# Retiming the per-block softmax-denominator work (sum, check, invert, spread, divide) and the fetch and projection gates in the attention stream loop

A Trainium2 kernel in Tile, reviewed for correctness before it was run.

## The reference

~~~python
import numpy as np
import jax
import jax.numpy as jnp
def _softmax(x, axis=-1):
    return jax.nn.softmax(x, axis=axis)
def _gelu(x):
    return jax.nn.gelu(x, approximate=True)
def _silu(x):
    return jax.nn.silu(x)
def _sigmoid(x):
    return jax.nn.sigmoid(x)
def _layernorm(x, axis=-1, eps=1e-5):
    m = jnp.mean(x, axis=axis, keepdims=True)
    v = jnp.var(x, axis=axis, keepdims=True)
    return (x - m) / jnp.sqrt(v + eps)
def _scatter_add(tgt, idx, src, axis=0):
    return tgt.at[idx].add(src)
def _segment_sum(src, seg, n):
    return jax.ops.segment_sum(src, seg, n)
kernel_name = 'mk_conv_seq_d1_conv_nchw512_3e84c6'
def setup_inputs(seed: int = 0):
    np.random.seed(seed)
    _w = jnp.asarray
    def _rec_inputs():
        import jax
        import jax.numpy as jnp
        _gk = jax.random.key(seed)
        x = -0.0001732 + 1 * jax.random.normal(jax.random.fold_in(_gk, 1), (4, 512, 48, 48), jnp.float32)
        return x
    x = _rec_inputs()
    def _L0_conv_setup():
        import math
        import jax, jax.numpy as jnp
        import numpy as np
        EPS = 1e-05
        NUM_GROUPS = 32
        def _group_norm(x, scale, bias):
            b, c, h, w = x.shape
            xr = x.reshape(b, NUM_GROUPS, c // NUM_GROUPS, h, w)
            mean = xr.mean(axis=(2, 3, 4), keepdims=True)
            var = xr.var(axis=(2, 3, 4), keepdims=True)
            xn = ((xr - mean) * jax.lax.rsqrt(var + EPS)).reshape(b, c, h, w)
            return xn * scale[None, :, None, None] + bias[None, :, None, None]
        key = jax.random.key(seed)
        ks = jax.random.split(key, 4)
        B, C, H, W = (4, 512, 48, 48)
        return {'x': jax.random.normal(ks[0], (B, C, H, W), dtype=jnp.float32), 'gn_scale': jnp.ones((C,), dtype=jnp.float32), 'gn_bias': jnp.zeros((C,), dtype=jnp.float32), 'qkv_w': jax.random.normal(ks[1], (3 * C, C), dtype=jnp.float32) * (1.0 / math.sqrt(C)), 'qkv_b': jnp.zeros((3 * C,), dtype=jnp.float32), 'proj_w': jax.random.normal(ks[2], (C, C), dtype=jnp.float32) * (1.0 / math.sqrt(C)), 'proj_b': jnp.zeros((C,), dtype=jnp.float32), 'num_heads': 8}
    _L0_conv_all = _L0_conv_setup()
    _L0_conv_in = {k: v for k, v in _L0_conv_all.items() if k in ('gn_scale', 'gn_bias', 'qkv_w', 'qkv_b', 'proj_w', 'proj_b', )}
    del _L0_conv_all
    return {
        "x": x,
        "L0_conv_gn_scale": _L0_conv_in["gn_scale"],
        "L0_conv_gn_bias": _L0_conv_in["gn_bias"],
        "L0_conv_qkv_w": _L0_conv_in["qkv_w"],
        "L0_conv_qkv_b": _L0_conv_in["qkv_b"],
        "L0_conv_proj_w": _L0_conv_in["proj_w"],
        "L0_conv_proj_b": _L0_conv_in["proj_b"],
    }
def reference(x, L0_conv_gn_scale, L0_conv_gn_bias, L0_conv_qkv_w, L0_conv_qkv_b, L0_conv_proj_w, L0_conv_proj_b):
    import jax
    import jax.numpy as jnp
    def _L0_conv_ref(x, gn_scale, gn_bias, qkv_w, qkv_b, proj_w, proj_b, num_heads):
        import math
        import jax, jax.numpy as jnp
        import numpy as np
        EPS = 1e-05
        NUM_GROUPS = 32
        def _group_norm(x, scale, bias):
            b, c, h, w = x.shape
            xr = x.reshape(b, NUM_GROUPS, c // NUM_GROUPS, h, w)
            mean = xr.mean(axis=(2, 3, 4), keepdims=True)
            var = xr.var(axis=(2, 3, 4), keepdims=True)
            xn = ((xr - mean) * jax.lax.rsqrt(var + EPS)).reshape(b, c, h, w)
            return xn * scale[None, :, None, None] + bias[None, :, None, None]
        b, c, hh, ww = x.shape
        t = hh * ww
        d = c // num_heads
        hn = _group_norm(x, gn_scale, gn_bias)
        qkv = jnp.einsum('oc,bchw->bohw', qkv_w, hn) + qkv_b[None, :, None, None]
        qkv = qkv.reshape(b, 3, num_heads, d, t).astype(jnp.float16)
        q, k, v = (qkv[:, 0], qkv[:, 1], qkv[:, 2])
        scale = jnp.asarray(1.0 / math.sqrt(math.sqrt(d)), dtype=jnp.float16)
        w = jnp.einsum('bhct,bhcs->bhts', q * scale, k * scale)
        w = jax.nn.softmax(w, axis=-1)
        a = jnp.einsum('bhts,bhcs->bhct', w, v).astype(jnp.float32)
        a = a.reshape(b, c, hh, ww)
        out = jnp.einsum('oc,bchw->bohw', proj_w, a) + proj_b[None, :, None, None]
        return x + out
    def _gn(v, G=32, eps=1e-5):
        B_, C_, H_, W_ = v.shape
        g = v.reshape(B_, G, C_ // G, H_, W_)
        m = jnp.mean(g, axis=(2, 3, 4), keepdims=True)
        s = jnp.var(g, axis=(2, 3, 4), keepdims=True)
        return ((g - m) / jnp.sqrt(s + eps)).reshape(v.shape)
    def _ln_c(v, eps=1e-6):
        m = jnp.mean(v, axis=1, keepdims=True)
        s = jnp.var(v, axis=1, keepdims=True)
        return (v - m) / jnp.sqrt(s + eps)
    def _ln_t(v, eps=1e-5):
        m = jnp.mean(v, axis=-1, keepdims=True)
        s = jnp.var(v, axis=-1, keepdims=True)
        return (v - m) / jnp.sqrt(s + eps)
    def _to_tokens(v):
        B_, C_, H_, W_ = v.shape
        return v.reshape(B_, C_, H_ * W_).transpose(0, 2, 1)
    def _from_tokens(t, like):
        B_, C_, H_, W_ = like.shape
        return t.transpose(0, 2, 1).reshape(B_, C_, H_, W_)
    x = _L0_conv_ref(x, L0_conv_gn_scale, L0_conv_gn_bias, L0_conv_qkv_w, L0_conv_qkv_b, L0_conv_proj_w, L0_conv_proj_b, 8)
    return x
~~~

## The kernel before

This version passed the check below.

Parts that the change does not touch are left out, as marked.

~~~python
import math
from collections import deque
from contextlib import ExitStack
import numpy as np
import concourse.bass as bass
import concourse.tile as tile
from concourse import mybir
from concourse._compat import with_exitstack
from concourse.masks import make_identity
F32 = mybir.dt.float32
F32R = mybir.dt.float32r
F16 = mybir.dt.float16
I32 = mybir.dt.int32
AF = mybir.ActivationFunctionType
ALU = mybir.AluOpType
AX = mybir.AxisListType
PSUM = bass.MemoryType.PSUM
DRAM = bass.MemoryType.DRAM
B, C, T = 4, 512, 48 * 48
HEADS, D = 8, 64
GROUP = C // 32
EPS = 1e-5
P = 128
NC = C // P
NPAIR = HEADS // 2
NG = B * NPAIR
NT = T // P
SCALE = float(np.float16(1.0 / math.sqrt(math.sqrt(D))))
BURST = 3
BEHIND = 2
LAG = 2
GTB = 384
GNB = T // GTB
GTPB = GTB // P
QB = 512
QBLOCKS = [(o, min(QB, T - o)) for o in range(0, T, QB)]
NQ = len(QBLOCKS)
SUM_MIN, SUM_MAX = 256.0, 60000.0
# ... lines 39 to 50 left out
):
    nc = tc.nc
    const = ctx.enter_context(tc.tile_pool(name="const", bufs=1))
    xpool = ctx.enter_context(tc.tile_pool(name="xpool", bufs=2))
    blkp = ctx.enter_context(tc.tile_pool(name="blkp", bufs=2))
    apool = ctx.enter_context(tc.tile_pool(name="apool", bufs=5))
    ppool = ctx.enter_context(tc.tile_pool(name="ppool", bufs=4))
    work = ctx.enter_context(tc.tile_pool(name="work", bufs=2))
    ps_s = ctx.enter_context(tc.tile_pool(name="ps_s", bufs=2, space=PSUM))
    ps_av = ctx.enter_context(tc.tile_pool(name="ps_av", bufs=1, space=PSUM))
    ps_m = ctx.enter_context(tc.tile_pool(name="ps_m", bufs=2, space=PSUM))
    ps_w = ctx.enter_context(tc.tile_pool(name="ps_w", bufs=1, space=PSUM))
    def load_x(b):
        chunks = []
        for c in range(NC):
            t = xpool.tile([P, T], F32, tag=f"x{c}", name=f"x_{b}_{c}")
# ... lines 67 to 72 left out
    gsc = const.tile([P, NC], F32, name="gsc")
    gbi = const.tile([P, NC], F32, name="gbi")
    bqkv = const.tile([P, 3 * NC], F32, name="bqkv")
    bproj = const.tile([P, NC], F32, name="bproj")
    wqkv = const.tile([P, NC, 3 * C], F32, name="wqkv")
    wproj = const.tile([P, NC, C], F32, name="wproj")
# ... lines 79 to 88 left out
    ident = const.tile([P, P], F16, name="ident")
    make_identity(nc, ident)
    gmat = const.tile([P, P // GROUP, GROUP], F32, name="gmat")
# ... lines 92 to 103 left out
    mhalf = const.tile([P, NC], F32, name="mhalf")
    nc.gpsimd.memset(mhalf, -0.5)
    bqk = const.tile([P, 2 * NC], F32, name="bqk")
    nc.vector.tensor_scalar(bqk, bqkv[:, : 2 * NC], SCALE, None, ALU.mult)
    kq = []
    for s in range(2):
        ke = const.tile([P, T], F16, name=f"ke{s}")
        ko = const.tile([P, T], F16, name=f"ko{s}")
        qe = const.tile([P, T], F16, name=f"qe{s}")
        qo = const.tile([P, T], F16, name=f"qo{s}")
        vv = const.tile([P, NT, 2, D + 1], F16, name=f"vv{s}")
# ... lines 115 to 121 left out
    for s in range(2):
        t = const.tile([P, GTB], F32, name=f"sums{s}")
# ... lines 124 to 126 left out
    def norm_items(b):
        mv = work.tile([P, NC, 2], F32, tag="mv", name=f"mv_{b}")
        items = []
        def chunk(c):
            st = work.tile([P, GNB, 6], F32, tag="st", name=f"st_{b}_{c}")
# ... lines 132 to 134 left out
        def finish():
            pm = ps_w.tile([P, NC], F32, tag="pw", name=f"gmean_{b}")
            nc.tensor.matmul(pm, gmat2, mv[:, :, 0], start=True, stop=True)
            mean = work.tile([P, NC], F32, tag="gmean", name=f"mean_{b}")
            nc.vector.tensor_copy(mean, pm)
            dev = work.tile([P, NC], F32, tag="gdev", name=f"dev_{b}")
            nc.vector.tensor_tensor(dev, mv[:, :, 0], mean, ALU.subtract)
            dev2 = work.tile([P, NC], F32, tag="gdev2", name=f"dev2_{b}")
            nc.vector.tensor_tensor(dev2, dev, dev, ALU.mult)
            var = work.tile([P, NC], F32, tag="gvar", name=f"var_{b}")
            nc.vector.tensor_tensor(var, mv[:, :, 1], dev2, ALU.add)
            pv = ps_w.tile([P, NC], F32, tag="pw", name=f"gvar_{b}")
            nc.tensor.matmul(pv, gmat2, var, start=True, stop=True)
            veps = work.tile([P, NC], F32, tag="veps", name=f"veps_{b}")
            nc.vector.tensor_scalar(veps, pv, EPS, None, ALU.add)
            rstd = work.tile([P, NC], F32, tag="rstd", name=f"rstd_{b}")
            nc.gpsimd.tensor_tensor(rstd, veps, mhalf, ALU.pow)
            ga = work.tile([P, NC], F32, tag="ga", name=f"ga_{b}")
            nc.vector.tensor_tensor(ga, rstd, gsc, ALU.mult)
            mga = work.tile([P, NC], F32, tag="mga", name=f"mga_{b}")
            nc.vector.tensor_tensor(mga, mean, ga, ALU.mult)
            gb = work.tile([P, NC], F32, tag="gb", name=f"gb_{b}")
# ... lines 157 to 162 left out
    def pair_items(g):
        b, pr = divmod(g, NPAIR)
        ke, ko, qe, qo, vv = kq[g % 2]
        hn, pw = {}, {}
        items = []
        def load_hn(key, j):
            t = blkp.tile([P, NC, GTB], F32, tag="blk", name=f"hn_{g}_{key}")
# ... lines 170 to 180 left out
        def mm(part, key, c, name):
            if c == 0:
                pw[name] = ps_w.tile([P, GTB], F32, tag="pw", name=f"{name}_{g}")
# ... lines 184 to 198 left out
        def put_qk(part, j, even, odd):
            def done(ps):
                col = part * NPAIR + pr
                for lo, t in ((0, even), (D, odd)):
                    nc.scalar.activation(
# ... lines 204 to 210 left out
        def put_v(j):
            def done(ps):
                vt = work.tile([P, GTB], F16, tag="vt", name=f"vt_{g}_{j}")
                col = 2 * NPAIR + pr
                nc.scalar.activation(vt, ps, AF.Identity, bias=bqkv[:, col : col + 1])
                pt = ps_w.tile([P, GTPB, 2, D], F16, tag="pw", name=f"vtr_{g}_{j}")
# ... lines 217 to 224 left out
        def max_tile(j, i, s, mx):
            t0 = (j * GTPB + i) * P
            for h, (q, k) in enumerate(((qe, ke), (qo, ko))):
                lo = h * D
                pm = ps_m.tile([P, GTB], F32, tag="pm", name=f"pm_{g}_{j}_{i}_{s}_{h}")
# ... lines 230 to 237 left out
        def put_max(j, mx):
            nm = work.tile([P, 2, GTPB], F32, tag="nm", name=f"nm_{g}_{j}")
            nc.vector.tensor_reduce(nm, mx, AX.X, ALU.max, negate=True)
            hl = work.tile([P, 2, GTPB, 2], F16, tag="hl", name=f"hl_{g}_{j}")
            nc.vector.tensor_copy(hl[:, :, :, 0], nm)
            nc.vector.tensor_tensor(hl[:, :, :, 1], nm, hl[:, :, :, 0], ALU.subtract)
            pt = ps_w.tile([P, GTB], F32, tag="pw", name=f"mt_{g}_{j}")
# ... lines 245 to 257 left out
        for j in range(GNB):
# ... lines 259 to 262 left out
            def new_mx(j=j, mx=mx):
                mx[0] = work.tile([P, 2, GTPB, GNB], F32, tag="mx", name=f"mx_{g}_{j}")
# ... lines 265 to 274 left out
    def proj_items(b, j):
        cols = bass.ts(j, GTB)
        at, pw = {}, {}
        def load():
            at[0] = blkp.tile([P, NC, GTB], F32, tag="blk", name=f"a32_{b}_{j}")
            for c in range(NC):
                nc.gpsimd.tensor_copy(at[0][:, c, :], atts[b * NPAIR + c][:, cols])
        def one(o, c):
            if c == 0:
                pw[o] = ps_w.tile([P, GTB], F32, tag="pw", name=f"pr_{b}_{j}_{o}")
# ... lines 285 to 302 left out
    def attend(g, items):
        ke, ko, qe, qo, vv = kq[g % 2]
        heads = ((ke, qe, D + 2), (ko, qo, P))
        att = apool.tile([P, T], F16, tag="att", name=f"att_{g}")
        atts[g] = att
        steps = [(j, h, s) for j in range(GNB) for h in range(2) for s in range(NT // 2)]
        total = sum(w for w, _ in items) or 1.0
        done, nxt = 0.0, 0
        pt, av, avs = {}, {}, {}
        def scores(k):
            j, h, s = steps[k]
            kk, qq, rows = heads[h]
            ps = ps_s.tile([P, 2, 512], F32, tag="ps", name=f"ps_{g}_{k}")
# ... lines 316 to 323 left out
            pt[k] = ppool.tile([P, 2, GTB], F16, tag="p", name=f"p_{g}_{k}")
            nc.scalar.activation(pt[k], ps[:, :, :GTB], AF.Exp)
        def values(k):
            j, h, s = steps[k]
            if s == 0:
                av[0] = ps_av.tile([D + 1, GTB], F32, tag="av", name=f"av_{g}_{j}_{h}")
# ... lines 330 to 340 left out
            if h == 0:
                avs[j] = work.tile([P, GTB], F32, tag="avs", bufs=3, name=f"avs_{g}_{j}")
# ... lines 343 to 345 left out
            nc.scalar.copy(sm[r : r + 1, :], av[0][D : D + 1, :])
            if h == 0 or j % 2 == 0:
                return
            inv = work.tile([P, GTB], F32, tag="inv", name=f"inv_{g}_{j}")
            nc.vector.reciprocal(inv[0:97, :], sm[0:97, :])
            for jj in (j - 1, j):
                r = 64 * (jj % 2)
                ib = work.tile([P, GTB], F32, tag="ib", name=f"ib_{g}_{jj}")
# ... lines 354 to 373 left out
    def merged(items, at_block):
        found = []
        for it in items:
            if it[0] == "block":
                found += at_block(it[1])
            else:
                found.append(it)
        return found
    nothing = lambda j: []
    for _, run in norm_items(0) + merged(pair_items(0), nothing):
        run()
    last = B * NPAIR - 1
    for g in range(last + 1):
        b, pr = divmod(g, NPAIR)
        items = []
        if pr == 1 and b + 1 < B:
# ... lines 390 to 414 left out
):
    nc = tc.nc
    RES = NC
    const = ctx.enter_context(tc.tile_pool(name="const", bufs=1))
    xpool = ctx.enter_context(tc.tile_pool(name="xpool", bufs=1))
    qkp = ctx.enter_context(tc.tile_pool(name="qkp", bufs=3))
    vpool = ctx.enter_context(tc.tile_pool(name="vpool", bufs=1))
    apool = ctx.enter_context(tc.tile_pool(name="apool", bufs=1))
    ppool = ctx.enter_context(tc.tile_pool(name="ppool", bufs=3))
    work = ctx.enter_context(tc.tile_pool(name="work", bufs=2))
    small = ctx.enter_context(tc.tile_pool(name="small", bufs=2))
    dram = ctx.enter_context(tc.tile_pool(name="dram", bufs=4, space=DRAM))
    ps_s = ctx.enter_context(tc.tile_pool(name="ps_s", bufs=3, space=PSUM))
    ps_av = ctx.enter_context(tc.tile_pool(name="ps_av", bufs=1, space=PSUM))
    ps_w = ctx.enter_context(tc.tile_pool(name="ps_w", bufs=1, space=PSUM))
    hn = {}
    SPARE = {(1, 2): lambda c: ("res", RES), (1, 3): lambda c: (f"a32_{c}", 1)}
    def load_x(b, j, c, engine):
        o, n = QBLOCKS[j]
        name = f"x_{b}_{c}_{j}"
        if (b, j) in SPARE:
            tag, bufs = SPARE[b, j](c)
            t = work.tile([P, n], F32, tag=tag, bufs=bufs, name=name)
        else:
            t = xpool.tile([P, n], F32, tag=f"x{c}_{j}", name=name)
# ... lines 440 to 444 left out
    gsc = const.tile([P, NC], F32, name="gsc")
    gbi = const.tile([P, NC], F32, name="gbi")
    bqkv = const.tile([P, 3 * NC], F32, name="bqkv")
    bproj = const.tile([P, NC], F32, name="bproj")
    wqkv = const.tile([P, NC, 3 * C], F32, name="wqkv")
# ... lines 450 to 458 left out
    for c in range(NC):
        for j in range(NQ):
            load_x(0, j, c, nc.scalar if c == 0 and j % 2 else nc.sync)
        if c == 0:
            load_w(1, slice(0, P), nc.scalar)
# ... lines 464 to 467 left out
    bv = const.tile([P, C], F32, name="bv")
    brow = dram.tile([1, C], F32, tag="brow", bufs=1, name="brow")
# ... lines 470 to 474 left out
    whi = const.tile([P, NC, C], F32R, name="whi")
    wlo = const.tile([P, NC, C], F32R, name="wlo")
    wproj = {}
    def load_wproj(c):
        wproj[c] = work.tile([P, C], F32, tag="res", bufs=RES, name=f"wproj_{c}")
# ... lines 480 to 486 left out
    mhalf = const.tile([P, 2], F32, name="mhalf")
    nc.gpsimd.memset(mhalf, -0.5)
    ones = const.tile([P, 1], F32, name="ones")
    nc.gpsimd.memset(ones, 1.0)
    ones16 = const.tile([P, D], F16, name="ones16")
    nc.gpsimd.memset(ones16, 1.0)
    fine = const.tile([P, 2 * QB // P], F32, name="fine")
    nc.gpsimd.memset(fine, 1.0)
    bq = const.tile([P, NC], F32, name="bq")
    bkq = const.tile([P, NC], F32, name="bkq")
# ... lines 497 to 500 left out
    def chain_bank(name):
        if alone[0]:
            return ps_s.tile([P, 2, QB], F32, tag="ps", name=name)[:, 0, :]
        last_bank[0] = ps_w.tile([P, QB], F32, tag="pw", name=name)
        return last_bank[0]
    def small_bank(name):
        return ps_w.tile([P, QB], F32, tag="pw", name=name)
    stat, coef, ab = {}, {}, {}
    ALL = range(NC)
    SQ = 32
    NGROUP = SQ // GROUP
    moments = const.tile([P, 3, SQ], F32, name="moments")
    nc.gpsimd.memset(moments, 1.0)
    def stats(b, j, c):
        if b not in stat:
            stat[b] = small.tile([P, NC, NQ, 6], F32, tag="st", bufs=1, name=f"st_{b}")
# ... lines 517 to 522 left out
    def small_tile(n, tag):
        return small.tile([P, n], F32, tag=tag, bufs=1, name=tag)
    def group_scale(b, chunks=ALL):
# ... lines 526 to 536 left out
        both = small_tile(SQ * 2, "both").rearrange("p (s c) -> p s c", s=2)
        spread = both.rearrange("p s (g j) -> p s g j", g=NGROUP)
        nc.vector.tensor_copy(
            spread[:, 0], grouped[:, :, 0:1].to_broadcast((P, NGROUP, GROUP))
        )
        coef[b, chunks[0]] = both, spread, rstd
    def coefficients(b, chunks=ALL):
        both, spread, rstd = coef.pop((b, chunks[0]))
        nc.vector.tensor_copy(
            spread[:, 1], rstd.unsqueeze(2).to_broadcast((P, NGROUP, GROUP))
        )
        cols = small_tile(SQ * 2, "cols").rearrange("p (s c) -> p s c", s=2)
        nc.vector.transpose(cols, both)
        cs = slice(chunks[0], chunks[-1] + 1)
        ga, mga, gb = (
            small.tile([P, NC], F32, tag=f"{n}{chunks[0] % 2}", name=f"{n}_{b}")[:, cs]
# ... lines 553 to 568 left out
    def piece(us, run, first=False, last=False, when=None):
        return [us, run, first, last, when, 0, NG]
    def chain_pieces(us, one, steps):
        def run(chunks):
# ... lines 573 to 579 left out
    HALVES = (range(NC // 2), range(NC // 2, NC))
    WHOLE = (range(NC),)
    qk, normed, now = {}, {}, [0]
    def qk_steps(g, part, j, bank=None):
        b, pr = divmod(g, NPAIR)
        o, n = QBLOCKS[j]
        pw = {0: bank}
        def one(c):
            if g not in qk:
                qk[g] = [
                    qkp.tile([P, T], F16, tag=a, name=f"{a}_{g}") for a in ("q", "k")
# ... lines 591 to 602 left out
            def evacuate():
                col = part * NPAIR + pr
                nc.vector.tensor_scalar(
                    qk[g][part][:, o : o + n],
# ... lines 607 to 617 left out
    def qk_chain(g, part, j):
        n = QBLOCKS[j][1]
        steps = qk_steps(g, part, j)
        return chain_pieces(n / 600.0, steps, HALVES if n == QB else WHOLE)
    HALF = QB // 2
    wino = []
    parts, weights, sent = {}, {}, {}
    pool_work = deque()
    def x_of(g, j, upper, second):
        b = g // NPAIR
        return [
            hn[b, 2 * upper + c, j][:, second * HALF : (second + 1) * HALF]
            for c in range(2)
        ]
    def w_of(g, part, upper):
        w0 = part * C + g % NPAIR * P
        return wqkv[:, 2 * upper : 2 * upper + 2, w0 : w0 + P]
    def weight_sums(g):
        a11, a12, a21, a22 = (w_of(g, part, up) for part in (0, 1) for up in (0, 1))
        s = [
            work.tile([P, 2, P], F32, tag=f"s{i}", bufs=1, name=f"s{i}_{g}")
# ... lines 639 to 645 left out
    def x_sums(k, which):
# ... lines 647 to 651 left out
        else:
            t = work.tile([P, 2, HALF], F32, tag=f"t{which}", name=f"t{which}_{g}_{j}")
            if which == 1:
                ins = b12, b11
            elif which == 3:
                ins = b22, b12
            else:
                ins = b22, [parts[k, 1][:, 0], parts[k, 1][:, 1]]
        for c in range(2):
            nc.gpsimd.tensor_tensor(t[:, c], ins[0][c], ins[1][c], ALU.subtract)
        parts[k, which] = t
    def free(k, which):
        if which == 0:
            return k == 0 or (k - 1, 3) in sent
        return k < 2 or (k - 2, {1: 3, 2: 4, 3: 2}[which]) in sent
    def is_normed(b, j):
        if b == 0:
            return None
        return lambda: all(normed.get((b, j, c), now[0]) < now[0] for c in ALL)
    def there(k):
        g, j = wino[k]
        b = g // NPAIR
        return b == 0 or all((b, j, c) in normed for c in ALL)
    def prepare(upto, count):
        while pool_work and count > 0:
            k, which = pool_work[0]
            if k > upto or not there(k) or not free(k, which):
                return
            pool_work.popleft()
            if which == 0:
                weight_sums(wino[k][0])
            else:
                x_sums(k, which)
            count -= 1
# ... lines 686 to 689 left out
    def temp(n, tag, name):
        return work.tile([P, n], F32, tag=tag, bufs=1, name=name)
# ... lines 692 to 703 left out
    def wino_pieces(g, js):
        b, pr = divmod(g, NPAIR)
        first = len(wino)
        for j in js:
            k = len(wino)
            if not wino or wino[-1][0] != g:
                pool_work.append((k, 0))
            wino.append((g, j))
# ... lines 712 to 719 left out
        def one(i, j):
            if g not in qk:
                qk[g] = [
                    qkp.tile([P, T], F16, tag=a, name=f"{a}_{g}") for a in ("q", "k")
# ... lines 724 to 772 left out
        us = QB / 300.0
        found = []
        for i, j in enumerate(js):
            for run in (one, two, three):
                p = piece(us, lambda run=run, i=i, j=j: run(i, j), True, True)
                p[4] = is_normed(b, j)
                found.append(p + [first + i])
        found.append(piece(us, four, True, True) + [first + 1])
        return found
    def small_pieces(g, j):
        n = QBLOCKS[j][1]
# ... lines 784 to 795 left out
        return [
            piece(us, lambda: one_part(0), True, False, is_normed(g // NPAIR, j)),
            piece(us, lambda: one_part(1), False, True),
        ]
    GROUPS = ((0, 1), (2, 3), (4,))
    def group_pieces(g, js):
        return wino_pieces(g, js) if len(js) == 2 else small_pieces(g, *js)
    vv = {}
    def v_chain(b, half, i):
        cols = bass.ts(half, C // 2)
        pw = {}
        def one(a):
            if a == 0:
                if i == 0:
                    vv[b, half] = vpool.tile(
# ... lines 811 to 835 left out
    atd, fetched, fetch_at = {}, {}, {}
    fetches, order = [], deque()
    proj_list = [
        (j, range(m, m + QB // n))
# ... lines 840 to 842 left out
    def rows_of(dram_tensor, b, j, chunks):
        o, n = QBLOCKS[j]
        found = dram_tensor[b, chunks[0] * P : (chunks[-1] + 1) * P, o : o + n]
        return found.rearrange("(m p) n -> p m n", p=P)
    def residual(b, j, chunks):
        n = QBLOCKS[j][1]
        if in_two(b, j):
            tag = f"x{chunks[0]}_{(j - NQ + 2) % 3}"
            xt = xpool.tile([P, QB], F32, tag=tag, name=f"r_{b}_{j}_{chunks[0]}")
        else:
            xt = work.tile(
# ... lines 854 to 862 left out
    def att32(b, j, pairs=range(NC)):
        o, n = QBLOCKS[j]
        for c in pairs:
            if left_over(b, j):
                t = xpool.tile([P, n], F32R, tag=f"x{c}_{j}", name=f"a32_{b}_{j}_{c}")
            else:
                t = work.tile(
                    [P, QB], F32R, tag=f"a32_{c}", bufs=1, name=f"a32_{b}_{j}_{c}"
                )
            at32[b, j, c] = t[:, :n]
            if b * NPAIR + c == NG - 1:
                source = atts[NG - 1][:, o : o + n]
            else:
                source = fetched[b, j][:, c, :n]
            nc.scalar.copy(at32[b, j, c], source)
        if pairs != LAST:
            next_fetch()
    def fetch(b, j):
        o, n = QBLOCKS[j]
        t = work.tile([P, NC, QB], F16, tag="attl", bufs=1, name=f"attl_{b}_{j}")
        pairs = NC - 1 if b == B - 1 else NC
        nc.sync.dma_start(
            t[:, :pairs, :n],
# ... lines 886 to 889 left out
    def next_fetch():
        if order:
            at, b, j = order.popleft()
            fetches.append((max(at, now[0] + 1), b, j))
    def is_fetched(b, j):
# ... lines 895 to 906 left out
    FIRST, LAST = range(NC - 1), range(NC - 1, NC)
    def proj_run(b, j, chunks, pairs=range(NC), bank=None):
# ... lines 909 to 915 left out
        def evacuate():
            if pairs == LAST:
                ps = bank[:, : len(chunks) * n].rearrange("p (m n) -> p m n", n=n)
                nc.vector.tensor_tensor(xt, ps, xt, ALU.add)
            else:
                for i, m in enumerate(chunks):
                    bias = bproj[:, m : m + 1]
# ... lines 923 to 937 left out
    def proj_pieces(b, j):
# ... lines 939 to 941 left out
        def begin():
            att32(b, j, LAST if in_two(b, j) else range(NC))
            if j == 0:
                ahead(0)
                ahead(1)
        pairs = LAST if in_two(b, j) else range(NC)
        chains = [
            proj_piece(b, j, chunks, pairs, lambda k=k: ahead(k + 2))
            for k, (jj, chunks) in enumerate(proj_list)
            if jj == j
        ]
        when = None if in_two(b, j) else is_fetched(b, j)
        return [piece(0.0, begin, when=when)], chains
    open_sums = set()
    av, acc, pts, avx, sums, rowd, ibs = {}, {}, {}, {}, {}, {}, {}
    stream = []
    for g in range(NG):
        for j, (o, n) in enumerate(QBLOCKS):
            count = NT * n // QB // BURST
            stream += [(g, j, k, k == count - 1) for k in range(count)]
    per_pair = len(stream) // NG
    per_batch = per_pair * NPAIR
    def scores(u):
        g, j, k, _ = u
# ... lines 966 to 968 left out
        pt = ppool.tile([P, BURST, 2, QB], F16, tag="p", name=f"p_{g}_{j}_{k}")
        for r in range(BURST):
            ps = ps_s.tile([P, 2, QB], F32, tag="ps", name=f"ps_{g}_{j}_{k}_{r}")
# ... lines 972 to 984 left out
    def values(u):
        g, j, k, last = u
        b, pr = divmod(g, NPAIR)
        o, n = QBLOCKS[j]
        per = QB // n
        pt = pts.pop(u)
        if k == 0:
            if j == 0 and g == NG - 1:
                atts[g] = apool.tile([P, T], F16, tag="att", name=f"att_{g}")
            av[0] = ps_av.tile([P, QB], F32, tag="av", name=f"av_{g}_{j}")
# ... lines 995 to 1006 left out
        if last and u is not stream[-1]:
            avx[g, j] = work.tile([P, QB], F32, tag="avx", name=f"avx_{g}_{j}")
            nc.scalar.copy(avx[g, j][:, :n], av[0][:, :n])
    def add(u):
        g, j, k, last = u
        pt = pts[u]
        if k == 0:
            acc[g, j] = [pt]
            return
        if j >= NQ - 2 and g == NG - 1 and (last or j == NQ - 1):
            acc[g, j].append(pt)
            return
        before = acc[g, j][0]
        if k == 1:
            acc[g, j] = [
                work.tile(
# ... lines 1023 to 1032 left out
    def add_up(g, j, bank=None, more=False):
# ... lines 1034 to 1036 left out
        if bank is None:
            sl = ps_av.tile([P, QB], F32, tag="av", name=f"sl_{g}_{j}")
# ... lines 1039 to 1058 left out
    def rows(g, j, sl):
        o, n = QBLOCKS[j]
        sx = work.tile([P, QB], F32, tag="rows", name=f"slx_{g}_{j}")
        nc.vector.tensor_copy(sx[:, :n], sl[:, :n])
        sm = small.tile([P, 2, QB // P], F32, tag="sums", name=f"sums_{g}_{j}")
# ... lines 1064 to 1067 left out
    def divide_here(g, j, source, products, engine):
        o, n = QBLOCKS[j]
        inv = work.tile([P, QB], F32, tag="rows", name=f"inv_{g}_{j}")
# ... lines 1071 to 1074 left out
    def check_sums(g, j):
# ... lines 1076 to 1078 left out
        for op, limit in ((ALU.is_ge, SUM_MIN), (ALU.is_le, SUM_MAX)):
            t = small.tile([P, 2, QB // P], F32, tag="in", name=f"in_{g}_{j}")
# ... lines 1081 to 1083 left out
    def invert(g, j):
        n = QBLOCKS[j][1]
        per = n // P
        inv = small.tile([P, 2, QB // P], F32, tag="inv", name=f"inv_{g}_{j}")
        nc.vector.reciprocal(inv[:, :, :per], sums[g, j][:, :, :per])
        row = dram.tile([2, QB], F32, tag="row", name=f"row_{g}_{j}")
# ... lines 1090 to 1093 left out
    def spread(g, j):
        n = QBLOCKS[j][1]
        row = rowd.pop((g, j))
        ib = work.tile([P, QB], F32, tag="rows", name=f"ib_{g}_{j}")
# ... lines 1098 to 1102 left out
    def divide(g, j):
        o, n = QBLOCKS[j]
        b, pr = divmod(g, NPAIR)
        if g == NG - 1:
            to = atts[g][:, o : o + n]
        else:
            to = work.tile([P, QB], F16, tag="att", name=f"att_{g}_{j}")[:, :n]
# ... lines 1110 to 1112 left out
        if g < NG - 1:
            if b not in atd:
                atd[b] = dram.tile([C, T], F16, tag="attd", bufs=2, name=f"attd_{b}")
            at = atd[b][pr * P : (pr + 1) * P, o : o + n]
            nc.gpsimd.dma_start(at, to)
    beside = []
    def put(pieces, after=0, need=NG):
        for p in pieces:
            p[5], p[6] = max(p[5], after), need
        beside.extend(pieces)
    def put_run(run, *args, when=None, after=0):
        put([piece(0.05, lambda: run(*args), when=when)], after)
    def reload(b, j):
        def run():
            load_block(b, j)
            n = now[0] + 3
            for c in range(NC):
                tasks.append((n, 0.65, lambda c=c: stats(b, j, c)))
            if j == NQ - 1:
                tasks.append((n, 0.65, lambda: aggregate(b)))
                tasks.append((n, 1.2, lambda: group_scale(b)))
                tasks.append((n, 0.9, lambda: coefficients(b)))
                for jj in range(NQ):
                    for c in range(NC):
                        run = lambda jj=jj, c=c: normalize(b, jj, c)
                        tasks.append((n, 0.55, run))
        loads.append((now[0] + 1, run))
    def normalize(b, j, c):
        norm(b, j, c)
        normed[b, j, c] = now[0]
    def do_tasks(room):
        while tasks and tasks[0][0] <= now[0] and room > 0:
            _, us, run = tasks.popleft()
            run()
            room -= us
    def put_qk(g, groups=GROUPS):
        for js in groups:
            put(group_pieces(g, js), (g - 2) * per_pair - 1, g)
    def put_v(b, half, tiles=range(0, NT, 2)):
        for i in tiles:
            g = b * NPAIR + 2 * half
            pieces = v_chain(b, half, i)
            last = (b, i * P // QB, NC - 1)
            if half == 0:
                pieces[0][4] = lambda last=last: normed.get(last, now[0]) < now[0]
            put(pieces, (g - 2) * per_pair + 1, g)
    ends = [i for i, u in enumerate(stream) if u[3]]
    projs = {(b, j): proj_pieces(b, j) for b in range(B) for j in range(NQ)}
    def ready(b, j):
        if b < B - 1:
            return BEHIND + 9
        return BEHIND + (4 if j == NQ - 3 else 5)
    def put_convert(b, j):
        end = ends[((b + 1) * NPAIR - 1) * NQ + j]
        put(projs[b, j][0], end + ready(b, j))
    def put_proj(b, j, ahead=None):
        end = ends[((b + 1) * NPAIR - 1) * NQ + j]
        for p in projs[b, j][1]:
            if ahead:
                put_run(*ahead.pop(0))
            put([p], end + ready(b, j) + 1)
    def put_first(b, j):
        for jj, chunks in proj_list:
            if jj == j:
                put([proj_piece(b, j, chunks, FIRST)])
    for b in range(B - 1):
        for j in range(NQ):
            order.append((ends[((b + 1) * NPAIR - 1) * NQ + j] + BEHIND + 7, b, j))
    for j in (NQ - 2, NQ - 3, NQ - 1, 0, 1):
        order.append((ends[(NG - 2) * NQ + j] + BEHIND + 7, B - 1, j))
    next_fetch()
    def taken(put_one, *args, **more):
        mark = len(beside)
        put_one(*args, **more)
        found, beside[mark:] = beside[mark:], []
        chains = []
        whole = True
        for p in found:
            if whole:
                chains.append([])
            chains[-1].append(p)
            whole = p[3] or p[0] < 0.1
        return chains
    def put_mixed(one, two):
        size = [sum(map(len, chains)) for chains in (one, two)]
        done = [0, 0]
        lists = [deque(one), deque(two)]
        while lists[0] or lists[1]:
            i = int(
                not lists[0]
                or bool(lists[1])
                and (done[1] + 0.5) * size[0] < (done[0] + 0.5) * size[1]
            )
            chain = lists[i].popleft()
            done[i] += len(chain)
            beside.extend(chain)
    def put_v_blocks(b, half, blocks):
        for j in blocks:
            o, n = QBLOCKS[j]
            put_v(b, half, range(o // P, (o + n) // P, 2))
    def put_projs(b, blocks, ahead=None):
        for j in blocks:
            put_proj(b, j, ahead)
            if j + 1 < NQ:
                put_convert(b, j + 1)
    for b in range(B):
        g = b * NPAIR
        old = b - 1
        if b == 0:
# ... lines 1222 to 1228 left out
            for block in SPARE:
                put_run(reload, *block)
        late = [js for js in GROUPS if (b + 1, js[0]) in SPARE]
        early = [js for js in GROUPS if js not in late]
        put_mixed(
            taken(put_qk, g + 2), taken(put_v_blocks, b, 1, [j for js in early for j in js])
# ... lines 1235 to 1238 left out
        if b == B - 1:
# ... lines 1240 to 1256 left out
            continue
        chains = taken(put_projs, old, range(2)) if b > 0 and not lies else []
        for i, js in enumerate(early):
            if lies and js == early[-1]:
# ... lines 1261 to 1264 left out
            for j in js:
                put_run(reload, b + 1, j)
        for js in late:
            put_mixed(taken(put_qk, g + 3, (js,)), taken(put_v_blocks, b, 1, js))
        if b > 0:
            put_projs(old, range(0 if lies else 2, NQ - 1))
        put_mixed(taken(put_qk, g + 4), taken(put_v, b + 1, 0))
        put_mixed(taken(put_qk, g + 5), taken(put_projs, old, (4,)) if b > 0 else [])
    six = [(1, j) for j in range(NQ)] + [(0, 0)]
    banks = [
        ps_s.tile([P, 2, QB], F32, tag="ps", name=f"ps_{i}") for i in range(3)
# ... lines 1276 to 1284 left out
        for j in range(NQ):
            if j == 2:
                coefficients(0, (c,))
                norm_chunk(0, c)
            if c + 1 < NC:
                stats(0, j, c + 1)
        if c + 1 < NC:
            aggregate(0, (c + 1,))
            group_scale(0, (c + 1,))
        for i, chain in enumerate(chains):
            evacuate = chain(c)
            if c == NC - 1 and i % 2 == 1:
                before()
                evacuate()
            before = evacuate
    for j in range(1, NQ):
        for p in qk_chain(0, 0, j):
            p[1]()
    for i in range(0, NT, 2):
        for p in v_chain(0, 0, i):
            p[1]()
    alone[0] = False
    credit = [0.0]
    def issue():
        us, run = beside.pop(0)[:2]
        run()
        credit[0] -= us
    def pace(n):
        rate, work = 0.0, 0.0
        for p in beside:
            us, need = p[0], p[6]
            work += us
            left = min(need * per_pair, len(stream) - 4) - n
            rate = max(rate, work / max(left, 1))
        credit[0] = min(credit[0] + rate, 4.0)
    def fill(n, tasks_too=True):
        idle = beside and beside[0][4] and not beside[0][4]()
        if ended(n - 1):
            room = 1.1 if idle else 0.0
        elif ended(n - BEHIND - 1):
            room = 1.1 if idle else 0.5
        else:
            room = 2.4 if idle else 0.8
        if tasks_too:
            do_tasks(room)
        closed = False
        while beside:
            us, _, first, last, when, after = beside[0][:6]
            if after > n or (first and closed) or (when and not when()):
                break
            if us > 0.1 and credit[0] < us / 2:
                break
            issue()
            closed = closed or last
        if tasks_too:
            turn = next((p[7] for p in beside if len(p) > 7), None)
            if turn is not None:
                prepare(turn + 1, 2)
    def wanted(g):
        while any(p[6] <= g for p in beside):
            while loads:
                loads.popleft()[1]()
            while tasks:
                tasks.popleft()[2]()
            issue()
            credit[0] = max(credit[0], 0.0)
    ended = lambda n: 0 <= n < len(stream) and stream[n][3]
    end = len(stream)
    soon = ends[-3:-1]
    def block_at(n):
        return stream[n][:2] if ended(n) and n not in soon else None
    def joined(n):
        g, j = stream[n][:2]
        return not (g == NG - 1 and j >= NQ - 2)
    for n in range(end):
        now[0] = n
        while loads and loads[0][0] <= n:
            loads.popleft()[1]()
        while fetches and fetches[0][0] <= n:
            fetch(*fetches.pop(0)[1:])
        summed = block_at(n - BEHIND - 1)
        pace(n)
        if summed:
            rows(*summed, add_up(*summed))
        wanted(stream[n][0])
        scores(stream[n])
        if n > 0:
            add(stream[n - 1])
        if summed:
            fill(n)
        if n >= BEHIND:
            values(stream[n - BEHIND])
        if block_at(n - BEHIND - 2):
            check_sums(*block_at(n - BEHIND - 2))
        if block_at(n - BEHIND - 3):
            spread(*block_at(n - BEHIND - 3))
        for late in (4, 5):
            found = block_at(n - BEHIND - late)
            if found and late == (4 if found[0] == NG - 1 else 5):
                divide(*found)
        if not summed:
            fill(n)
        if block_at(n - BEHIND - 2):
            invert(*block_at(n - BEHIND - 2))
        for r in range(1, BURST):
            if ended(n - r) and joined(n - r):
                join(*stream[n - r][:2], r)
        if n - BEHIND in soon:
            g, j = stream[n - BEHIND][:2]
            sx = rows(g, j, add_up(g, j))
            if n - BEHIND == soon[1]:
                divide_here(g, j, sx, avx[g, j], nc.gpsimd)
        if n - BEHIND - 1 == soon[0]:
            check_sums(g, j)
            invert(g, j)
        if n - BEHIND - 2 == soon[0]:
            spread(g, j)
            divide(g, j)
    g, b, j = NG - 1, B - 1, NQ - 1
    n = QBLOCKS[j][1]
    values(stream[-2])
    while loads:
        loads.popleft()[1]()
    check_sums(g, NQ - 2)
    att32(b, NQ - 2, LAST)
    sl = ps_s.tile([P, 2, QB], F32, tag="ps", name="sl_last")[:, 0, :]
    add_up(g, j, sl, more=True)
    add(stream[-1])
    values(stream[-1])
    add_up(g, j, sl)
    every = fine.shape[1] + n
    fines = work.tile([P, QB], F32, tag="rows", name="fines")[:, :every]
    ok = work.tile([P, QB], F32, tag="avx", name="ok")[:, :n]
    nc.scalar.copy(fines[:, :n], sl[:, :n])
    nc.gpsimd.tensor_scalar(ok, fines[:, :n], SUM_MIN, None, ALU.is_ge)
    nc.gpsimd.tensor_scalar(fines[:, :n], fines[:, :n], SUM_MAX, None, ALU.is_le)
    nc.gpsimd.tensor_tensor(fines[:, :n], fines[:, :n], ok, ALU.mult)
    nc.gpsimd.tensor_copy(fines[:, n:], fine)
    divide_here(g, j, sl, av[0], nc.vector)
    att32(b, j, LAST)
    while beside or loads:
        while loads:
            loads.popleft()[1]()
# ... lines 1428 to 1431 left out
    for i, (jj, chunks) in enumerate(rest):
        if i % 2 == 0:
            banks = ps_s.tile([P, 2, QB], F32, tag="ps", name=f"rest_{i}")
        ends_of.append(proj_run(b, jj, chunks, LAST, banks[:, i % 2, :]))
    good = small.tile([P, 1], F32, tag="good", bufs=1, name="good")
    pf = small_bank("count")[:1, :1]
    for i, (evacuate, store) in enumerate(ends_of):
# ... lines 1439 to 1443 left out
        evacuate()
        store(nc.scalar if i % 2 else nc.sync)
@with_exitstack
def group_norm_attention(ctx: ExitStack, tc: tile.TileContext, *args):
    nc = tc.nc
    keep = ctx.enter_context(tc.tile_pool(name="keep", bufs=1))
    flag = keep.tile([1, 1], I32, name="flag")
# ... lines 1451 to 1470 left out
):
# ... lines 1472 to 1485 left out
    args = [
        nc.dram_tensor(n, a.shape, mybir.dt.from_np(a.dtype), kind="ExternalInput").ap()
        for n, a in arrays.items()
    ]
    out = nc.dram_tensor("out_dram", (B, C, T), F32, kind="ExternalOutput").ap()
# ... lines 1491 to 1495 left out
~~~

## The change

The change moves the tail work of every attention block but the last three one stream unit later. The ones-matmul that adds up the exponentials, the row extraction, range check, reciprocal, broadcast and divide each run one step further behind the end of their block. The aim is to give the vector adds and joins more time before TensorE needs their result. The fetch times, the projection gates and the room that `fill` leaves for side tasks are shifted to match.

~~~diff
--- before.py
+++ after.py
@@ -1159,10 +1159,10 @@
     ends = [i for i, u in enumerate(stream) if u[3]]
     projs = {(b, j): proj_pieces(b, j) for b in range(B) for j in range(NQ)}
     def ready(b, j):
         if b < B - 1:
-            return BEHIND + 9
-        return BEHIND + (4 if j == NQ - 3 else 5)
+            return BEHIND + 10
+        return BEHIND + (4 if j == NQ - 3 else 7)
     def put_convert(b, j):
         end = ends[((b + 1) * NPAIR - 1) * NQ + j]
         put(projs[b, j][0], end + ready(b, j))
     def put_proj(b, j, ahead=None):
@@ -1176,11 +1176,11 @@
             if jj == j:
                 put([proj_piece(b, j, chunks, FIRST)])
     for b in range(B - 1):
         for j in range(NQ):
-            order.append((ends[((b + 1) * NPAIR - 1) * NQ + j] + BEHIND + 7, b, j))
+            order.append((ends[((b + 1) * NPAIR - 1) * NQ + j] + BEHIND + 8, b, j))
     for j in (NQ - 2, NQ - 3, NQ - 1, 0, 1):
-        order.append((ends[(NG - 2) * NQ + j] + BEHIND + 7, B - 1, j))
+        order.append((ends[(NG - 2) * NQ + j] + BEHIND + 8, B - 1, j))
     next_fetch()
     def taken(put_one, *args, **more):
         mark = len(beside)
         put_one(*args, **more)
@@ -1320,9 +1320,9 @@
     def fill(n, tasks_too=True):
         idle = beside and beside[0][4] and not beside[0][4]()
         if ended(n - 1):
             room = 1.1 if idle else 0.0
-        elif ended(n - BEHIND - 1):
+        elif ended(n - BEHIND) or ended(n - BEHIND - 2):
             room = 1.1 if idle else 0.5
         else:
             room = 2.4 if idle else 0.8
         if tasks_too:
@@ -1361,9 +1361,9 @@
         while loads and loads[0][0] <= n:
             loads.popleft()[1]()
         while fetches and fetches[0][0] <= n:
             fetch(*fetches.pop(0)[1:])
-        summed = block_at(n - BEHIND - 1)
+        summed = block_at(n - BEHIND - 2)
         pace(n)
         if summed:
             rows(*summed, add_up(*summed))
         wanted(stream[n][0])
@@ -1373,20 +1373,20 @@
         if summed:
             fill(n)
         if n >= BEHIND:
             values(stream[n - BEHIND])
-        if block_at(n - BEHIND - 2):
-            check_sums(*block_at(n - BEHIND - 2))
         if block_at(n - BEHIND - 3):
-            spread(*block_at(n - BEHIND - 3))
-        for late in (4, 5):
+            check_sums(*block_at(n - BEHIND - 3))
+        if block_at(n - BEHIND - 4):
+            spread(*block_at(n - BEHIND - 4))
+        for late in (5, 6):
             found = block_at(n - BEHIND - late)
-            if found and late == (4 if found[0] == NG - 1 else 5):
+            if found and late == (5 if found[0] == NG - 1 else 6):
                 divide(*found)
         if not summed:
             fill(n)
-        if block_at(n - BEHIND - 2):
-            invert(*block_at(n - BEHIND - 2))
+        if block_at(n - BEHIND - 3):
+            invert(*block_at(n - BEHIND - 3))
         for r in range(1, BURST):
             if ended(n - r) and joined(n - r):
                 join(*stream[n - r][:2], r)
         if n - BEHIND in soon:
~~~

## The check

The check is the build for the chip, then a run in the instruction-level simulator with its race detector on. The run must end, and the outputs must be finite and agree with the reference within bounds. The ways it can end:

A. it passes
B. a data race: two accesses to the same memory (SBUF, PSUM or DRAM) that nothing orders, a PSUM bank conflict among them
C. a semaphore race: a wait that different increments can meet, or an increment or clear that is not ordered with a wait and can change what the wait sees
D. deadlock or hang: instructions wait on each other for ever, whether the build finds the cycle, the simulator stops, or the run times out
E. NaN or inf turns up in an output or on the way
F. wrong values: finite, but they differ from the reference by more than the check allows
G. a read of memory that was never written or still holds another tile's data, or an access out of bounds
H. the build refuses the kernel: no space, an operand or instruction that the hardware rules do not allow, or a check of the builder such as low-precision accumulation
I. the chip stops the program with an error

## The review, before the run

**Stream layout.** Blocks of 512 columns have 18·512/512/3 = 6 units and the 256-column block has 3, so a pair has 27 units. Block 0 of pair 0 is units 0–5 and block 1 is units 6–11.

**PSUM slot "av" (least trusted).** `ps_s` has 3 buffers of two banks, and `ps_av` and `ps_w` have one bank each. That is 6+1+1 = 8, all the banks the Trainium skill's PSUM page gives. The single `ps_av` slot serves two tiles of one tag: `av[0] = ps_av.tile(... tag="av", name=f"av_{g}_{j}")` in `values`, and `sl = ps_av.tile(... tag="av", name=f"sl_{g}_{j}")` in `add_up`.

- Before: block 0 is summed at n = 8. `rows(*summed, add_up(*summed))` stands ahead of `values(stream[6])`, which opens block 1's accumulator. The order is av(0), sl(0), av(1), so each tile finishes before the next starts.
- After: `summed = block_at(n - BEHIND - 2)` fires at n = 9. `values(stream[6])` already wrote av(1) at n = 8. The order is av(0), av(1), sl(0). av(1) is freed only after `values(stream[11])` at n = 13 and the copy into `avx`. Thus sl(0) must wait for all of block 1.

It becomes a cycle if finishing block 1 needs sl(0).

**The accumulator "acc".** `add_up(0,0)` reads `acc[0,0]`. Block 1's accumulator is first written by `add(stream[7])` (k == 1), at n = 8. The old order put `add_up` before `add` in that same iteration, so one buffer was enough. Now the sum comes an iteration later.

The `bufs` of this `work.tile(` is in omitted lines. The call is split over lines as though it carries an explicit `bufs`, and SBUF looks nearly full. `a32`, `attl` and `xpool` are single-buffered, and residuals borrow `xpool` tags. One buffer is likely.

With one buffer the cycle closes:
- acc(1) waits for acc(0), which `add_up(0,0)` must read.
- That matmul waits for the slot of av(1).
- av(1) needs the values of units 6–11.
- Probability tiles have `ppool` `bufs=3`, taken by units 6, 7 and 8. Units 6 and 7 cannot be released until the blocked k == 1 add reads them, and unit 8's add follows it.
- Unit 9's `scores` therefore gets no `pt`, and block 1 never ends.

The build should report this at the first block boundary.

**Checked, with e a block's end:**
- `avx`, 2 buffers: written at e+2 and divided at e+8. Around the short block, writes fall at e−4, e+2 and e+5, and the first of these is divided at e+2. Safe.
- `rows`, 2 buffers: `slx` at e+4 and `ib` at e+6. The short block's `slx` at e+7 reuses the first slot after `sums` is extracted. Safe.
- DRAM `atd`: written by `divide` at e+8, fetched at e+10 or later. Safe.
- Last batch: block 1 ends at 416 and is divided at 423; its convert is gated at 416+9 = 425. Block 2's special path divides at 426; its gate is 422+6 = 428. Safe.
- The `soon` path still sums directly after the last `values`. It is unchanged.
- `join` runs at e+1 and e+2, before the sum at e+4. Safe.
- For batches before the last, projection starts at e+12 or later, after av of the following block ends at e+8, so there the `pw` bank adds no cycle.
- Shapes, dtypes, arithmetic and matmul flags are untouched, and Tile generates the semaphores. Races, NaN and wrong values have little room.

Chances: A 0.17, B 0.01, C 0.01, D 0.76, E 0.01, F 0.01, G 0.01, H 0.02, I 0.00.

Forecast: D.

## The result

The version deadlocked.

~~~text
DeadlockException: Deadlock detected!
Tile acc_0_1_883 (needed by I-884, InstTensorTensor from kernel.py::1027) is waiting for a slot of tag 'acc' of pool 'work' (bufs=1); all of that tag's slots are held by acc_0_0_653.
Tile sl_0_0_907 (needed by I-908, InstMatmult from kernel.py::1048) is waiting for a slot of tag 'av' of pool 'ps_av' (bufs=1); all of that tag's slots are held by av_0_1_885.
If the tiles on a line above must be live at the same time, raise bufs= for their tag or give some of them another tag.
  line 1491, in kernel: with tile.TileContext(nc) as tc:
~~~

## The repair

A later version passed the same check. Against the failing version:

~~~diff
--- before.py
+++ after.py
@@ -1154,38 +1154,38 @@
             pieces = v_chain(b, half, i)
             last = (b, i * P // QB, NC - 1)
             if half == 0:
                 pieces[0][4] = lambda last=last: normed.get(last, now[0]) < now[0]
             put(pieces, (g - 2) * per_pair + 1, g)
     ends = [i for i, u in enumerate(stream) if u[3]]
     projs = {(b, j): proj_pieces(b, j) for b in range(B) for j in range(NQ)}
     def ready(b, j):
         if b < B - 1:
-            return BEHIND + 10
-        return BEHIND + (4 if j == NQ - 3 else 7)
+            return BEHIND + 9
+        return BEHIND + (4 if j == NQ - 3 else 5)
     def put_convert(b, j):
         end = ends[((b + 1) * NPAIR - 1) * NQ + j]
         put(projs[b, j][0], end + ready(b, j))
     def put_proj(b, j, ahead=None):
         end = ends[((b + 1) * NPAIR - 1) * NQ + j]
         for p in projs[b, j][1]:
             if ahead:
                 put_run(*ahead.pop(0))
             put([p], end + ready(b, j) + 1)
     def put_first(b, j):
         for jj, chunks in proj_list:
             if jj == j:
                 put([proj_piece(b, j, chunks, FIRST)])
     for b in range(B - 1):
         for j in range(NQ):
-            order.append((ends[((b + 1) * NPAIR - 1) * NQ + j] + BEHIND + 8, b, j))
+            order.append((ends[((b + 1) * NPAIR - 1) * NQ + j] + BEHIND + 7, b, j))
     for j in (NQ - 2, NQ - 3, NQ - 1, 0, 1):
-        order.append((ends[(NG - 2) * NQ + j] + BEHIND + 8, B - 1, j))
+        order.append((ends[(NG - 2) * NQ + j] + BEHIND + 7, B - 1, j))
     next_fetch()
     def taken(put_one, *args, **more):
         mark = len(beside)
         put_one(*args, **more)
         found, beside[mark:] = beside[mark:], []
         chains = []
         whole = True
         for p in found:
             if whole:
@@ -1315,19 +1315,19 @@
             us, need = p[0], p[6]
             work += us
             left = min(need * per_pair, len(stream) - 4) - n
             rate = max(rate, work / max(left, 1))
         credit[0] = min(credit[0] + rate, 4.0)
     def fill(n, tasks_too=True):
         idle = beside and beside[0][4] and not beside[0][4]()
         if ended(n - 1):
             room = 1.1 if idle else 0.0
-        elif ended(n - BEHIND) or ended(n - BEHIND - 2):
+        elif ended(n - BEHIND - 1):
             room = 1.1 if idle else 0.5
         else:
             room = 2.4 if idle else 0.8
         if tasks_too:
             do_tasks(room)
         closed = False
         while beside:
             us, _, first, last, when, after = beside[0][:6]
             if after > n or (first and closed) or (when and not when()):
@@ -1356,45 +1356,45 @@
     def joined(n):
         g, j = stream[n][:2]
         return not (g == NG - 1 and j >= NQ - 2)
     for n in range(end):
         now[0] = n
         while loads and loads[0][0] <= n:
             loads.popleft()[1]()
         while fetches and fetches[0][0] <= n:
             fetch(*fetches.pop(0)[1:])
-        summed = block_at(n - BEHIND - 2)
+        summed = block_at(n - BEHIND - 1)
         pace(n)
         if summed:
             rows(*summed, add_up(*summed))
         wanted(stream[n][0])
         scores(stream[n])
         if n > 0:
             add(stream[n - 1])
         if summed:
             fill(n)
         if n >= BEHIND:
             values(stream[n - BEHIND])
+        if block_at(n - BEHIND - 2):
+            check_sums(*block_at(n - BEHIND - 2))
         if block_at(n - BEHIND - 3):
-            check_sums(*block_at(n - BEHIND - 3))
-        if block_at(n - BEHIND - 4):
-            spread(*block_at(n - BEHIND - 4))
-        for late in (5, 6):
+            spread(*block_at(n - BEHIND - 3))
+        for late in (4, 5):
             found = block_at(n - BEHIND - late)
-            if found and late == (5 if found[0] == NG - 1 else 6):
+            if found and late == (4 if found[0] == NG - 1 else 5):
                 divide(*found)
         if not summed:
             fill(n)
-        if block_at(n - BEHIND - 3):
-            invert(*block_at(n - BEHIND - 3))
-        for r in range(1, BURST):
-            if ended(n - r) and joined(n - r):
-                join(*stream[n - r][:2], r)
+        if block_at(n - BEHIND - 2):
+            invert(*block_at(n - BEHIND - 2))
+        if ended(n - 1) and joined(n - 1):
+            for r in range(1, BURST):
+                join(*stream[n - 1][:2], r)
         if n - BEHIND in soon:
             g, j = stream[n - BEHIND][:2]
             sx = rows(g, j, add_up(g, j))
             if n - BEHIND == soon[1]:
                 divide_here(g, j, sx, avx[g, j], nc.gpsimd)
         if n - BEHIND - 1 == soon[0]:
             check_sums(g, j)
             invert(g, j)
         if n - BEHIND - 2 == soon[0]:
~~~

## Which parts matter

Each of these was run through the same check:

- only the part of the repair at lines 1163 to 1164 (from `return BEHIND + 10`) of the failing version: deadlocked, as before
- only the part of the repair at lines 1180 to 1182 (from `order.append((ends[((b + 1) * NPAIR - 1) * NQ + j] + BEHIND + 8, b, j)`) of the failing version: deadlocked, as before
- only the part of the repair at lines 1324 to 1324 (from `elif ended(n - BEHIND) or ended(n - BEHIND - 2):`) of the failing version: deadlocked, as before
- only the part of the repair at lines 1365 to 1365 (from `summed = block_at(n - BEHIND - 2)`) of the failing version: passed the check
- only the part of the repair at lines 1387 to 1391 (from `if block_at(n - BEHIND - 3):`) of the failing version: deadlocked, as before

## Why

**The two single slots.** The tool gives `bufs=1` for tag 'acc' of `work` and for tag 'av' of `ps_av`. The 'av' slot serves both the accumulator that `values` opens, `av[0] = ps_av.tile(... tag="av", ...)`, and the sum tile that `add_up` opens when it is given no bank, `sl = ps_av.tile([P, QB], F32, tag="av", name=f"sl_{g}_{j}")`.

**Order before the change.** A full block has 6 units, so block 0 of pair 0 is units 0 to 5 and block 1 is units 6 to 11. With `summed = block_at(n - BEHIND - 1)` and `BEHIND = 2`, block 0 is summed at n = 8.

In that trip `rows(*summed, add_up(*summed))` comes first. Then `add(stream[n - 1])` takes unit 7, whose k is 1, and makes the accumulator of block 1. Then `values(stream[n - BEHIND])` takes unit 6, whose k is 0, and opens `av_0_1`. Both new tiles therefore come after the last use of what they replace.

**Order after the change.** `summed = block_at(n - BEHIND - 2)` first names block 0 at n = 9, while the `add` and `values` calls stay at n = 8. In code order:

1. n = 8: the first write of `acc_0_1` (I-884). The slot is held by `acc_0_0`, which is still to be read by `add_up` for block 0.
2. n = 8: `av_0_1` opens and takes the free 'av' slot.
3. n = 9: the first matmul of `add_up(0, 0)` writes `sl_0_0` (I-908). The slot is held by `av_0_1`.

So I-884 waits for `acc_0_0`, which is released only after `add_up(0, 0)`. That call waits for `av_0_1`, which is released only after the values of units 6 to 11 and the copy into `avx` at n = 13. The tool's rising numbers 883, 885 and 907 agree with this order.

**Closing the ring.** The message does not say what keeps `av_0_1` from finishing. The printed code offers one path. `ppool` has `bufs=3`, and units 6, 7 and 8 fill it. At k = 0 `add` keeps unit 6's tile itself (`acc[g, j] = [pt]`), and the k = 1 addition, which is I-884, combines it with unit 7's tile. Neither tile can be released before I-884 runs, nor can unit 8's, whose addition continues the same accumulator. Unit 9 would then find no tile for its exponentials; but `fast_path` runs under `manual_schedule` with all engines, so on TensorE unit 9's scores and the values of units 7 to 11 already stand behind the waiting I-908 and never reach `av_0_1`. This edge is derived from the code and is not in the tool's text.

**What repairs it.** Line 1365 alone, put back to `summed = block_at(n - BEHIND - 1)`, passed the check with every other changed line left in place. It is a cure and not a silencing: the last reads of `acc_0_0` again stand before the write of `acc_0_1`, and `sl_0_0` again takes and leaves its slot before `av_0_1` opens.

**What does not.** Four other parts, each alone, deadlocked as before:

- the `ready` values;
- the `order` offsets;
- the `elif` in `fill`;
- lines 1387 to 1391, which hold the `invert` offset and the regrouped `join` calls.

The hunk that moves `check_sums`, `spread` and `divide` back was not run alone. Since line 1365 passed without it, it is not needed.

**Not settled.** A second 'acc' buffer, as the tool's hint suggests, was not run. A second 'av' buffer has no room: `ps_s` takes 3 × 2 banks, and `ps_av` and `ps_w` take one each, which is all 8 banks that the Trainium skill's PSUM page gives.

## On a chip

The build stops with `DeadlockException`, so no program from this version reaches a chip. The tool message and the code show a real cyclic need for two slots rather than an overcautious checker, but nothing shown says what such a program would do on silicon.

## The review in hindsight

The forecast of D was right, and the review named both slots in the tool's message. The deciding step was to write out the order of tiles in the shared slot before and after: "The order is av(0), av(1), sl(0)". It then looked for something that block 1 needs from the late sum. That led to `acc`, where it counted block 1's first write at n = 8 against a sum at n = 9.

It held the buffer count of `acc` as likely rather than known, because that argument is in lines left out. The tool confirmed one buffer. Its last link, through the three `ppool` buffers, is not what closes the ring here: on TensorE unit 9's scores already stand behind the waiting I-908.

## What to carry to other kernels

When a consumer is moved one trip later in a software pipeline, list for each single-buffered tag the code order of the old tile's last use and the new tile's first write. A delay of one trip can swap the two. Where one slot serves two kinds of tile, as 'av' did for the accumulator and the sum, write out their full sequence and ask whether the current holder can finish without the tile that waits. Here the line that times the sum, `summed = ...`, decided the result alone; moving the fetch gates, the pacing or `invert` back did not help.
